# A change to a kernel

A Trainium2 kernel in raw Bass. Each change is traced through the code before it is run; then its result is given, and at the end why.

## The inputs

From the reference program:

~~~python
kernel_name = 'mk_decoder_preln_d2_seqx_r4_e7abf7'
~~~

The reference program's inputs, by name, type and shape:

~~~text
x: float32 [4, 512, 512]
ctx_1024: float32 [4, 512, 256]
L0_attn_in_proj_w: float32 [2048, 512]
L0_attn_conv_w: float32 [1024, 4]
L0_attn_conv_b: float32 [1024]
L0_attn_x_proj_w: float32 [160, 1024]
L0_attn_dt_ln_w: float32 [128]
L0_attn_B_ln_w: float32 [16]
L0_attn_C_ln_w: float32 [16]
L0_attn_dt_proj_w: float32 [1024, 128]
L0_attn_dt_bias: float32 [1024]
L0_attn_A_log: float32 [1024, 16]
L0_attn_D_skip: float32 [1024]
L0_attn_out_proj_w: float32 [512, 1024]
L0_xattn_Wq: float32 [512, 2048]
L0_xattn_Wk: float32 [256, 2048]
L0_xattn_Wv: float32 [256, 2048]
L0_xattn_Wo: float32 [2048, 512]
L0_xattn_gq: float32 [128]
L0_xattn_gk: float32 [128]
L0_ffn_gate_w: float32 [8, 512]
L0_ffn_W: float32 [512, 512]
L0_ffn_atoms: float32 [64, 4096]
L0_ffn_expert_atom_weights: float32 [8, 64]
L0_ffn_importance: float32 [8, 4096]
L0_ffn_mask_idx: int32 [4096]
L1_attn_Wq: float32 [512, 512]
L1_attn_Wk: float32 [512, 512]
L1_attn_Wv: float32 [512, 512]
L1_attn_Wo: float32 [512, 512]
L1_xattn_Wq: float32 [512, 512]
L1_xattn_bq: float32 [512]
L1_xattn_Wk: float32 [256, 512]
L1_xattn_bk: float32 [512]
L1_xattn_Wv: float32 [256, 512]
L1_xattn_bv: float32 [512]
L1_xattn_Wkv_dca: float32 [256, 1024]
L1_xattn_bkv_dca: float32 [1024]
L1_xattn_qn_w: float32 [32]
L1_xattn_qn_b: float32 [32]
L1_xattn_kn_w: float32 [32]
L1_xattn_kn_b: float32 [32]
L1_xattn_kn_dca_w: float32 [32]
L1_xattn_kn_dca_b: float32 [32]
L1_xattn_Wo: float32 [512, 512]
L1_xattn_bo: float32 [512]
L1_ffn_gate_w: float32 [12, 512]
L1_ffn_w1: float32 [12, 64, 512]
L1_ffn_w2: float32 [12, 512, 64]
L1_ffn_w3: float32 [12, 64, 512]
~~~

## The kernel

This version passes the check below. Parts that the changes do not touch are left out, as marked.

~~~python
import math
from contextlib import ExitStack, contextmanager
import numpy as np
import concourse.bass as bass
from concourse import mybir
F32 = mybir.dt.float32
BF16 = mybir.dt.bfloat16
I32 = mybir.dt.int32
U32 = mybir.dt.uint32
ALU = mybir.AluOpType
ACT = mybir.ActivationFunctionType
AX_X = mybir.AxisListType.X
ABSMAX = bass.bass_isa.ReduceOp.absmax
ds = bass.ds
P = 128
NB = 4
S = 512
H = 512
T = NB * S
TT = S // P
HC = H // P
# ... lines 22 to 24 left out
def section(nc, *names):
    with ExitStack() as ctx:
        sems = [ctx.enter_context(nc.semaphore(n, num=FIRST_SEM + k)) for k, n in enumerate(names)]
        with nc.Block() as block:
            yield (block, *sems)
        nc.all_engine_barrier(sems_to_clear=range(FIRST_SEM, FIRST_SEM + len(names)))
class Order:
    def __init__(self, eng, sem):
        self.eng, self.sem, self.n = eng, sem, 0
    def after(self, ins):
        ins.then_inc(self.sem, 1)
        self.n += 1
        self.eng.wait_ge(self.sem, self.n)
def flat(ap):
    return ap.rearrange("p a n -> p (a n)")
def spread(ap, n):
    return ap.unsqueeze(1).broadcast_to([ap.shape[0], n, ap.shape[1]])
def along(ap, n):
    return ap.unsqueeze(2).broadcast_to([ap.shape[0], ap.shape[1], n])
# ... lines 44 to 46 left out
    for _ in range(4):
        own.after(dve.tensor_tensor(t, r, r, ALU.mult))
        own.after(dve.scalar_tensor_tensor(out=t, in0=t, scalar=-0.5, in1=v, op0=ALU.mult, op1=ALU.mult))
        own.after(dve.scalar_tensor_tensor(out=r, in0=t, scalar=1.5, in1=r, op0=ALU.add, op1=ALU.mult))
# ... lines 51 to 53 left out
        def _(pool):
            pool.memset(ident[:], 0.0).then_inc(s_pool, 1)
            pool.wait_ge(s_pool, 1)
            pool.affine_select(out=ident[:], in_=ident[:], compare_op=ALU.not_equal, fill=1.0, base=0,
                               pattern=[[-1, P]], channel_multiplier=1).then_inc(s_pool, 1)
        @block.vector
        def _(dve):
            dve.wait_ge(s_pool, 2)
            dve.tensor_copy(identb[:], ident[:])
def norm_all(nc, tag, xa, xT, ident, quant=None, loads=(), rows=None, gate=None):
    NT, R = NB * TT, 4
    RX = NT if rows is not None else R
    GR = 1 if quant is not None else 2
# ... lines 67 to 72 left out
        ps = ctx.enter_context(nc.psum_tensor(f"nps_{tag}", [P, R, H], F32))
# ... lines 74 to 160 left out
CT = DIN // P
# ... lines 162 to 171 left out
        def sb(name, shape, dt, c=ctx):
            return c.enter_context(nc.sbuf_tensor(name, shape, dt))
# ... lines 174 to 184 left out
        sel = sb("sel", [2 * NS, 2 * NS, P], BF16)
# ... lines 186 to 216 left out
            def _(sp):
                sp.dma_start(cw[:], A["conv_w"]).then_inc(s_ld, 16)
                sp.dma_start(cb[:], A["conv_b"]).then_inc(s_ld, 16)
                sp.dma_start(dtb[:], A["dt_bias"]).then_inc(s_ld, 16)
                sp.dma_start(dsk[:], A["D_skip"]).then_inc(s_ld, 16)
                sp.dma_start(alog[:], A["A_log"]).then_inc(s_ld, 16)
                sp.wait_ge(s_ld, 80)
# ... lines 224 to 238 left out
            def _(pool):
                pool.memset(sel[:], 0.0).then_inc(s_pool, 1)
                pool.wait_ge(s_pool, 1)
                pool.affine_select(out=sel[:], in_=sel[:], compare_op=ALU.not_equal, fill=1.0, base=0,
                                   pattern=[[-1, 2 * NS], [0, P]], channel_multiplier=1)
                pool.wait_ge(s_mx, 1)
                pool.partition_all_reduce(mxa[:], mx[:], P, ABSMAX).then_inc(s_mxa, 1)
# ... lines 246 to 294 left out
        ps = ctx.enter_context(nc.psum_tensor("ip_ps", [P, 2, NB * S], F32))
# ... lines 296 to 299 left out
            def _(pool):
                pool.memset(hs[:, :, :, 0:PAD], 0.0)
# ... lines 302 to 361 left out
        def sb(name, shape, dt):
            return ctx.enter_context(nc.sbuf_tensor(name, shape, dt))
        ps = ctx.enter_context(nc.psum_tensor("xp_ps", [P, TT, 512], F32))
# ... lines 365 to 372 left out
        parts = ((0, RK), (RK, NS), (RK + NS, NS))
# ... lines 374 to 445 left out
        def sb(name, shape, dt):
            return ctx.enter_context(nc.sbuf_tensor(name, shape, dt))
# ... lines 448 to 458 left out
            def _(dve):
                dve.memset(lift[:, 0:1], 128.0 - MAGIC)
                dve.memset(lift[:, 1:2], 255.0)
                dve.tensor_scalar(dsk[:], dsk[:], 1.0 / (S_U * S_B * S_C), None, ALU.mult)
# ... lines 463 to 511 left out
        def _(pool):
            for j in range(CT):
                pool.wait_ge(s_l, j + 1)
                pool.wait_ge(s_ln, j + 1)
                pool.tensor_tensor(dt[:, j, :], dt[:, j, :], w[:, j % 2, :], ALU.add).then_inc(s_lp, 1)
# ... lines 517 to 544 left out
    table, locu, tot, cell, old, new, s_gather, s_scatter = rmw
# ... lines 546 to 553 left out
        def _(sp):
            for k in range(TPT):
                sp.wait_ge(s_scatter, (step + k + 1) * 16)
                sp.sem_inc(s_go, 1)
# ... lines 558 to 676 left out
        ps = ctx.enter_context(nc.psum_tensor("op_ps", [P, 8, H], F32))
        with section(nc, "op_mm", "op_out", *(f"op_x{b}" for b in range(NB))) as (block, s_mm, s_out, *s_x):
            @block.sync
            def _(sp):
                for b in range(NB):
                    sp.dma_start(xa[:, b * TT:(b + 1) * TT, :], x_dram[:, b * TT:(b + 1) * TT, :]).then_inc(s_x[b], 16)
                for b in range(NB):
                    sp.wait_ge(s_x[b], 16)
# ... lines 685 to 694 left out
            def _(dve):
                for t in range(NB * TT):
                    if t % TT == 0:
                        dve.wait_ge(s_x[t // TT], 16)
                    dve.wait_ge(s_mm, t + 1)
                    dve.scalar_tensor_tensor(out=xa[:, t, :], in0=ps[:, t % 8, :], scalar=kk[:, W_OUT:W_OUT + 1],
                                             in1=xa[:, t, :], op0=ALU.mult, op1=ALU.add).then_inc(s_out, 1)
# ... lines 702 to 707 left out
        def sb(name, shape, dt=F32):
            return ctx.enter_context(nc.sbuf_tensor(name, shape, dt))
        xT = sb("c0_xT", [P, HC, T])
# ... lines 711 to 716 left out
        ones = sb("c0_ones", [P, 1])
# ... lines 718 to 726 left out
        sm = sb("c0_sm", [P, 12, TT])
# ... lines 728 to 732 left out
        ps = ctx.enter_context(nc.psum_tensor("c0_ps", [P, 8, S], F32))
# ... lines 734 to 736 left out
            def _(dve):
                dve.memset(ones[:], 1.0)
                dve.tensor_tensor(gqk[:], g2[:, 0:1], g2[:, 1:2], ALU.mult)
# ... lines 740 to 886 left out
NE0, NATOM, NSP = 8, 64, 4096
ST = NSP // P
CELLS = H * H
def sparse_table(nc, A, locu, tot, ident, loads):
    with ExitStack() as ctx:
        def sb(name, shape, dt=F32):
            return ctx.enter_context(nc.sbuf_tensor(name, shape, dt))
# ... lines 894 to 901 left out
        row = sb("sp_row", [P, ST], I32)
# ... lines 903 to 907 left out
        low = sb("sp_low", [P, ST, P])
# ... lines 909 to 913 left out
        with section(nc, "sp_ld", "sp_ldw", "sp_mx", "sp_e", "sp_awn", "sp_tr", "sp_awT", "sp_del", "sp_sig",
# ... lines 915 to 928 left out
            def _(pool):
                pool.iota(spare[:], pattern=[[0, 1]], base=CELLS, channel_multiplier=1,
                          allow_small_or_imprecise_dtypes=True).then_inc(s_sp, 1)
                pool.wait_ge(s_eq, 1)
                pool.affine_select(out=low[:], in_=eq[:], compare_op=ALU.is_gt, fill=0.0, base=0,
                                   pattern=[[0, ST], [-1, P]], channel_multiplier=1).then_inc(s_low, 1)
            @block.scalar
            def _(act):
                act.wait_ge(s_ld, 80)
                act.activation(imp[:], imp[:], ACT.Sigmoid).then_inc(s_sig, 1)
                act.wait_ge(s_mx, 1)
                act.activation(ae[:], aw[:], ACT.Exp, bias=am[:, 1:2], accum_out=am[:, 2:3]).then_inc(s_e, 1)
# ... lines 941 to 954 left out
            def _(dve):
# ... lines 956 to 963 left out
                dve.tensor_tensor(eq[:], along(idxf[:], P), idxb[:].rearrange("p (i q) -> p i q", q=P),
                                  ALU.is_equal).then_inc(s_eq, 1)
# ... lines 966 to 969 left out
                dve.wait_ge(s_tr, 1)
# ... lines 971 to 975 left out
                dve.wait_ge(s_low, 1)
                own.after(dve.tensor_reduce(cnt[:], low[:], AX_X, ALU.add))
                own.after(dve.tensor_scalar(cnt[:], cnt[:], 0.0, None, ALU.is_gt))
                dve.wait_ge(s_sp, 1)
                own.after(dve.tensor_scalar(tmp[:], locf[:], spare[:], -1.0, ALU.subtract, ALU.mult))
                own.after(dve.tensor_tensor(tmp[:], tmp[:], cnt[:], ALU.mult))
                own.after(dve.tensor_tensor(locf[:], locf[:], tmp[:], ALU.add))
# ... lines 983 to 1004 stand in the diff
        yt = sb("e0_yt", [P, YR, H])
        gy = sb("e0_gy", [P, GR, H])
        lg = sb("e0_lg", [P, NTT, NE0])
        top = sb("e0_top", [P, NTT, 8])
        ti = sb("e0_ti", [P, NTT, 8], U32)
        tf = sb("e0_tf", [P, NTT, 8])
        it = sb("e0_it", [P, NTT, NE0])
        rw = sb("e0_rw", [P, 4, NTT])
        M = sb("e0_M", [P, NA, NE0])
        pre = sb("e0_pre", [P, NE0, NA])
        tot = sb("e0_tot", [P, NE0, NA])
        keep = sb("e0_keep", [P, NE0, NA])
        pos = sb("e0_pos", [P, NA, NE0])
        tri = sb("e0_tri", [P, P])
        ones = sb("e0_ones", [P, P])
        ex = sb("e0_ex", [P, 4, NE0])
        exi = sb("e0_exi", [P, NE0], I32)
        tile_f = sb("e0_tile_f", [P, TL])
        slot_f = sb("e0_slot_f", [P, P])
        token = sb("e0_token", [P, 2, NTT])
        te = sb("e0_te", [P, TL, NE0])
        tef = sb("e0_tef", [P, TL])
        tei = sb("e0_tei", [P, TL], I32)
# ... lines 1028 to 1052 stand in the diff
                for q in range(YR):
                    sp.wait_ge(s_st[q], 16 * len(range(q, TL, YR)))
            @block.gpsimd
            def _(pool):
                own = Order(pool, s_ownp)
                pool.iota(it[:], pattern=[[0, NTT], [1, NE0]], base=0, channel_multiplier=0,
                          allow_small_or_imprecise_dtypes=True)
                pool.iota(slot_f[:], pattern=[[1, P]], base=0, channel_multiplier=0,
                          allow_small_or_imprecise_dtypes=True)
                pool.iota(tile_f[:], pattern=[[1, TL]], base=0, channel_multiplier=0,
                          allow_small_or_imprecise_dtypes=True)
                pool.iota(token[:], pattern=[[0, 2], [P, NTT]], base=0, channel_multiplier=1,
                          allow_small_or_imprecise_dtypes=True)
                pool.memset(ones[:], 1.0)
                pool.memset(tri[:], 0.0)
                own.after(pool.memset(keep[:], 1.0))
# ... lines 1069 to 1080 stand in the diff
                                            bass.IndirectOffsetOnAxis(ap=ids[:, i:i + 1], axis=0)
                                            ).then_inc(s_x[i % XR], 16)
                pool.wait_ge(s_row, 1)
                for q in range(YR):
                    pool.wait_ge(s_st[q], 16 * len(range(q, TL, YR)))
                for n in range(NA):
                    j, k = divmod(n, 2)
                    if n >= GR:
                        pool.wait_ge(s_out, n - GR + 1)
                    a = k * NTT + j
                    pool.indirect_dma_start(gy[:, n % GR, :], None, parts,
                                            bass.IndirectOffsetOnAxis(ap=row_u[:, a:a + 1], axis=0)
                                            ).then_inc(s_g[n % GR], 16)
            @block.tensor
            def _(pe):
                pe.wait_ge(s_it, 1)
                pe.wait_ge(s_M, 1)
# ... lines 1098 to 1103 left out
                def turned(i):
# ... lines 1105 to 1111 left out
                for i in range(TL):
                    if i + 1 < TL:
                        turned(i + 1)
                    pe.wait_ge(s_xe, i + 1)
                    pe.wait_ge(s_de, i + 1)
                    if i >= 2:
                        pe.wait_ge(s_ye, i - 1)
# ... lines 1119 to 1121 left out
                    ins.then_inc(s_y, 1)
            @block.scalar
            def _(act):
                act.wait_ge(s_df, 1)
                act.activation(rw[:, 1, :], rw[:, 0, :], ACT.Exp).then_inc(s_e2, 1)
                act.wait_ge(s_tei, 1)
                act.wait_ge(s_dw, HC)
                for i in range(TL):
# ... lines 1130 to 1139 stand in the diff
                own.after(dve.tensor_scalar(lg[:].rearrange("p j e -> p (j e)"), lps[:, 0:NTT * NE0], -50.0, 50.0,
                                            ALU.max, ALU.min))
                for j in range(NTT):
                    ins = dve.max(top[:, j, :], lg[:, j, :])
                own.after(ins)
                for j in range(NTT):
# ... lines 1146 to 1148 left out
                dve.wait_ge(s_it, 1)
                for k in range(2):
                    ins = dve.tensor_tensor(M[:, k * NTT:(k + 1) * NTT, :], it[:], along(tf[:, :, k], NE0), ALU.is_equal)
                ins.then_inc(s_M, 1)
                dve.tensor_tensor(rw[:, 0, :], top[:, :, 1], top[:, :, 0], ALU.subtract).then_inc(s_df, 1)
                dve.wait_ge(s_cum, 1)
# ... lines 1155 to 1174 left out
                for q in range(4):
                    lo, hi = q * NA // 4, (q + 1) * NA // 4
# ... lines 1177 to 1189 left out
                def turned(i):
                    dve.wait_ge(s_xT, i + 1)
                    if i >= 2:
                        dve.wait_ge(s_y, i - 1)
                    dve.tensor_copy(xsT[:, i % 2], xps[:, i % 2]).then_inc(s_xe, 1)
# ... lines 1195 to 1212 left out
        def sb(name, shape, dt=F32):
            return ctx.enter_context(nc.sbuf_tensor(name, shape, dt))
        w = {n: sb(f"a1_{n}", [P, HC, H]) for n in ("wq", "wk", "wv", "wo")}
        xT = sb("a1_xT", [P, HC, T])
        xs = sb("a1_xs", [P, HC, S])
# ... lines 1218 to 1223 left out
        sm = sb("a1_sm", [P, 4, HC])
# ... lines 1225 to 1322 left out
        def sb(name, shape, dt=F32, c=ctx):
            return c.enter_context(nc.sbuf_tensor(name, shape, dt))
        wo = sb("c1_wo", [P, HC, H])
        xT = sb("c1_xT", [P, HC, T])
# ... lines 1327 to 1352 left out
    ps = ctx.enter_context(nc.psum_tensor("q1_ps", [P, 8, S], F32))
# ... lines 1354 to 1488 left out
def heads1(nc, qT, kT, v, wo, xa, ident, ctx):
    RING = 4
    ps = ctx.enter_context(nc.psum_tensor("h1_ps", [P, 8, S], F32))
# ... lines 1492 to 1495 left out
    sm = ctx.enter_context(nc.sbuf_tensor("h1_sm", [P, RING, 4, 2, 2], F32))
# ... lines 1497 to 1512 left out
    with section(nc, "h1_S", "h1_bias", "h1_exp", "h1_rl", "h1_pd", "h1_T", "h1_ea", "h1_O", "h1_Oe", "h1_Y", "h1_ye",
# ... lines 1514 to 1593 left out
        def _(dve):
            own = Order(dve, s_own)
            def added(b, j, bank):
                dve.wait_ge(s_Y, b * TT + j + 1)
                xt = xa[:, b * TT + j, :]
                dve.tensor_tensor(xt, ps[:, bank, :], xt, ALU.add).then_inc(s_ye, 1)
            for s in range(N + 3):
                if s < N:
# ... lines 1602 to 1606 left out
                    dve.tensor_scalar(sm[:, q, 1, 0, :], sm[:, q, 0, 0, :], -scale, None, ALU.mult).then_inc(s_bias, 1)
                if 1 <= s <= N:
# ... lines 1609 to 1611 left out
                    dve.reciprocal(sm[:, q, 3].rearrange("p a i -> p (a i)"),
                                   sm[:, q, 2].rearrange("p a i -> p (a i)")).then_inc(s_rl, 1)
# ... lines 1614 to 1617 left out
                    x = pr[:, q, :, MAIN:S]
                    dve.tensor_tensor(x, x, along(sm[:, q, 3, 1, :], DCA), ALU.mult).then_inc(s_pd, 1)
                if s >= 3 and finished(s - 3):
                    added(*finished(s - 3), YB)
            for j in range(TT):
# ... lines 1623 to 1801 stand in the diff
    rows = nc.dram_tensor("token_rows", (T, H), F32, kind="Internal").ap()
    parts = nc.dram_tensor("expert_rows", ((2 * T // P + NE0 - 1) * P, H), F32, kind="Internal").ap()
    with ExitStack() as ctx:
        ident = ctx.enter_context(nc.sbuf_tensor("ident", [P, P], F32))
        identb = ctx.enter_context(nc.sbuf_tensor("identb", [P, P], BF16))
        constants(nc, ident, identb)
        locu = ctx.enter_context(nc.sbuf_tensor("locu", [P, ST], U32))
        tot = ctx.enter_context(nc.sbuf_tensor("tot", [P, ST, NE0], F32))
        cell = ctx.enter_context(nc.sbuf_tensor("cell", [P, TPT], U32))
        old = ctx.enter_context(nc.sbuf_tensor("old", [P, 2, NE0], F32))
        new = ctx.enter_context(nc.sbuf_tensor("new", [P, 2, NE0], F32))
        s_gather = ctx.enter_context(nc.semaphore("table_gather"))
        s_scatter = ctx.enter_context(nc.semaphore("table_scatter"))
        rmw = (table, locu, tot, cell, old, new, s_gather, s_scatter)
        assert NB * CT == ST
        xa = ctx.enter_context(nc.sbuf_tensor("xa", [P, NB * TT, H], F32))
        with ExitStack() as c2:
            u = c2.enter_context(nc.sbuf_tensor("u", [P, CT, T], BF16))
            gate = c2.enter_context(nc.sbuf_tensor("gate", [P, CT, T], BF16))
# ... lines 1821 to 1828 left out
                (raw_out.rearrange("p (c n) -> p c n", c=CT), A["out_proj_wT"].rearrange("(c p) n -> p c n", p=P)),
                (xa[:], x_dram)])
            with section(nc, "zero_own") as (block, s_zero):
                @block.gpsimd
                def _(pool):
# ... lines 1834 to 1843 stand in the diff
    d = {"x": i["x"]}
    for n in ("in_proj_w", "x_proj_w", "dt_proj_w", "out_proj_w"):
        d[n + "T"] = c(i["L0_attn_" + n].T)
    for n in ("conv_b", "dt_bias", "D_skip"):
        d[n] = c(i["L0_attn_" + n].reshape(CT, P).T)
# ... lines 1849 to 1872 left out
    d["c1_wkv"] = c(np.stack([k, v, kd, vd]).reshape(4, KC, P, H).transpose(2, 0, 1, 3))
    d["c1_bk"], d["c1_bv"] = (c(x) for x in apart(np.concatenate([i["L1_xattn_bk"], i["L1_xattn_bv"]])))
    d["c1_bkd"], d["c1_bvd"] = c(i["L1_xattn_bkv_dca"][:H]), c(i["L1_xattn_bkv_dca"][H:])
    for n, m in (("wq", "Wq"), ("wo", "Wo"), ("bq", "bq"), ("bo", "bo")):
        d["c1_" + n] = i["L1_xattn_" + m]
# ... lines 1878 to 1886 stand in the diff
    from concourse.bass_utils import run_bass_kernel_spmd as _run
    nc = _bacc.Bacc("TRN2", target_bir_lowering=False, num_devices=1)
    arrays, A = {}, {}
    for name, a in _laid_out(inputs).items():
        arrays[f"in_{name}_dram"] = a
        A[name] = nc.dram_tensor(f"in_{name}_dram", a.shape, mybir.dt.from_np(a.dtype), kind="ExternalInput").ap()
# ... lines 1893 to 1896 left out
~~~

## The check

Each version is built for the chip and then run in the instruction-level simulator with its race detector on. The run must end, and the outputs must be finite and agree with the reference within bounds. A version can fail by a data race, a semaphore race, a deadlock, NaN or inf, wrong values, a read of memory that it has not written, or a refusal by the build. The simulator fills memory that was never written with NaN and refuses most reads of bytes that still belong to an earlier tile.

## Change 1, to the kernel above

~~~diff
--- before.py
+++ after.py
@@ -983,22 +983,27 @@
                 dve.tensor_copy(locu[:], locf[:])
                 dve.wait_ge(s_tot, 1)
                 dve.tensor_copy(tot[:].rearrange("p i e -> p (i e)"), ip[:, 2, 0:ST * NE0])
-XR, YR, GR = 4, 3, 6
-def experts0(nc, A, table, rows, parts, xa, ident):
+XR, YR, GR = 4, 3, 8
+def experts0(nc, A, table, rows, parts, xa, ident, held):
     NTT = NB * TT
     NA = 2 * NTT
     TL = 2 * T // P + NE0 - 1
     with ExitStack() as ctx:
         def sb(name, shape, dt=F32):
             return ctx.enter_context(nc.sbuf_tensor(name, shape, dt))
+        s_x = [held.enter_context(nc.semaphore(f"e0_x{q}")) for q in range(XR)]
+        s_g = [held.enter_context(nc.semaphore(f"e0_g{q}")) for q in range(GR)]
         gw = sb("e0_gw", [P, HC, NE0])
         wT = sb("e0_wT", [P, HC, H])
+        raw = sb("e0_raw", [P, 2, H * NE0])
+        chunk = [table[c * P * H:(c + 1) * P * H, :].rearrange("(p r) e -> p (r e)", p=P) for c in range(HC)]
         lps = ctx.enter_context(nc.psum_tensor("e0_lps", [P, S], F32))
         with ExitStack() as c2:
             xT = c2.enter_context(nc.sbuf_tensor("e0_xT", [P, HC, T], F32))
-            norm_all(nc, "e0", xa, xT, ident, loads=[(wT[:], A["e0_wT"].rearrange("(c p) n -> p c n", p=P))],
+            norm_all(nc, "e0", xa, xT, ident, loads=[(wT[:], A["e0_wT"].rearrange("(c p) n -> p c n", p=P)),
+                                                      *((raw[:, c, :], chunk[c]) for c in range(2))],
                      rows=rows, gate=(gw, A["e0_gwT"].rearrange("(c p) e -> p c e", p=P), lps))
-        d = sb("e0_d", [P, HC, H * NE0])
+        d = sb("e0_d", [P, HC, NE0, H])
         de = sb("e0_de", [P, 2, HC, H])
         xs = sb("e0_xs", [P, XR, H])
         xsT = sb("e0_xsT", [P, 2, HC, P])
@@ -1028,25 +1033,24 @@
         dst = sb("e0_dst", [P, 3, NA])
         dsi = sb("e0_dsi", [P, 3, NA], I32)
         row_u = sb("e0_row", [P, NA], U32)
-        low = sb("e0_low", [P, NA, P])
+        low = flat(gy[:]).rearrange("p (a q) -> p a q", q=P)
         high = sb("e0_high", [P, NA, TL])
         ids = sb("e0_ids", [P, TL], U32)
         cum = ctx.enter_context(nc.psum_tensor("e0_cum", [P, 2, NA * NE0], F32))
         lst = ctx.enter_context(nc.psum_tensor("e0_lst", [P, TL], F32))
         xps = ctx.enter_context(nc.psum_tensor("e0_xps", [P, 2, HC, P], F32))
         yps = ctx.enter_context(nc.psum_tensor("e0_yps", [P, 2, H], F32))
-        with section(nc, "e0_it", "e0_d", "e0_dw", "e0_M", "e0_cum", "e0_df", "e0_e2", "e0_rw", "e0_tei", "e0_low", "e0_lst",
+        with section(nc, "e0_it", "e0_d2", "e0_d3", "e0_dw", "e0_M", "e0_cum", "e0_df", "e0_e2", "e0_rw", "e0_tei", "e0_low", "e0_lst",
                      "e0_ids", "e0_row", "e0_xT", "e0_xe", "e0_de", "e0_y", "e0_ye", "e0_out", "e0_own", "e0_ownp",
-                     *(f"e0_x{q}" for q in range(XR)), *(f"e0_st{q}" for q in range(YR)),
-                     *(f"e0_g{q}" for q in range(GR))) as (
-                block, s_it, s_d, s_dw, s_M, s_cum, s_df, s_e2, s_rw, s_tei, s_low, s_lst, s_ids, s_row, s_xT, s_xe, s_de, s_y,
-                s_ye, s_out, s_own, s_ownp, *rings):
-            s_x, s_st, s_g = rings[:XR], rings[XR:XR + YR], rings[XR + YR:]
+                     *(f"e0_st{q}" for q in range(YR))) as (
+                block, s_it, s_d2, s_d3, s_dw, s_M, s_cum, s_df, s_e2, s_rw, s_tei, s_low, s_lst, s_ids, s_row, s_xT, s_xe, s_de, s_y,
+                s_ye, s_out, s_own, s_ownp, *s_st):
+            s_d = (s_d2, s_d3)
             @block.sync
             def _(sp):
-                for c in range(HC):
-                    sp.dma_start(d[:, c, :], table[c * P * H:(c + 1) * P * H, :].rearrange("(p r) e -> p (r e)", p=P)
-                                 ).then_inc(s_d, 16)
+                for c in range(2, HC):
+                    sp.wait_ge(s_dw, c - 1)
+                    sp.dma_start(raw[:, c % 2, :], chunk[c]).then_inc(s_d[c - 2], 16)
                 for i in range(TL):
                     sp.wait_ge(s_ye, i + 1)
                     sp.dma_start(parts[i * P:(i + 1) * P, :], yt[:, i % YR, :]).then_inc(s_st[i % YR], 16)
@@ -1069,12 +1073,17 @@
                 pool.memset(keep[:, :, 0:1], 0.0)
                 pool.affine_select(out=tri[:], in_=tri[:], compare_op=ALU.is_ge, fill=-1.0, base=0, pattern=[[1, P]],
                                    channel_multiplier=-1).then_inc(s_it, 1)
-                pool.wait_ge(s_d, 16 * HC)
-                for c in range(HC):
-                    cells = d[:, c, :].rearrange("p (r e) -> p r e", e=NE0)
-                    pool.tensor_tensor(cells, cells, along(wT[:, c, :], NE0), ALU.add).then_inc(s_dw, 1)
+                def weights(c):
+                    if c >= 2:
+                        pool.wait_ge(s_d[c - 2], 16)
+                    pool.tensor_tensor(d[:, c], raw[:, c % 2, :].rearrange("p (r e) -> p e r", e=NE0),
+                                       spread(wT[:, c, :], NE0), ALU.add).then_inc(s_dw, 1)
+                for c in range(HC - 1):
+                    weights(c)
                 pool.wait_ge(s_ids, 1)
                 for i in range(TL):
+                    if i == XR:
+                        weights(HC - 1)
                     if i >= XR:
                         pool.wait_ge(s_xT, i - XR + 1)
                     pool.indirect_dma_start(xs[:, i % XR, :], None, rows,
@@ -1130,10 +1139,8 @@
                     e = act.value_load(tei[0:1, i:i + 1], min_val=0, max_val=NE0 - 1)
                     if i >= 2:
                         act.wait_ge(s_y, i - 1)
-                    for c in range(HC):
-                        src = d[:, c, :].rearrange("p (r e) -> p r e", e=NE0)[:, :, ds(e, 1)].rearrange("p r a -> p (r a)")
-                        ins = act.activation(de[:, i % 2, c, :], src, ACT.Copy)
-                    ins.then_inc(s_de, 1)
+                    act.activation(de[:, i % 2], d[:, :, ds(e, 1), :].rearrange("p c a r -> p (c a) r"),
+                                   ACT.Copy).then_inc(s_de, 1)
             @block.vector
             def _(dve):
                 own = Order(dve, s_own)
@@ -1623,179 +1630,258 @@
                 added(NB - 1, j, YB - j % 2 * 4)
 NE1, FE, SLOTS = 12, 64, 2
 CAP = math.ceil(T / NE1 * 1.25)
-FT = NE1 * FE // P
+HALF = CAP // 2
 NTT = NB * TT
-def experts1(nc, A, xa, out, ident):
+XR1, YR1 = 6, 4
+def experts1(nc, A, rows, parts, xa, out, ident, held):
+    NA = SLOTS * NTT
+    TL = 2 * NE1
+    assert CAP == 2 * HALF and HALF <= P
     with ExitStack() as ctx:
-        def sb(name, shape, dt=F32, c=ctx):
-            return c.enter_context(nc.sbuf_tensor(name, shape, dt))
-        xT = sb("e1_xT", [P, HC, T])
+        def sb(name, shape, dt=F32):
+            return ctx.enter_context(nc.sbuf_tensor(name, shape, dt))
+        s_x = [held.enter_context(nc.semaphore(f"e1_x{q}")) for q in range(XR1)]
+        s_g = [held.enter_context(nc.semaphore(f"e1_g{q}")) for q in range(GR)]
         gw = sb("e1_gw", [P, HC, NE1])
-        w1 = sb("e1_w1", [P, HC, NE1 * FE])
-        w3 = sb("e1_w3", [P, HC, NE1 * FE])
-        w2 = sb("e1_w2", [P, FT, H])
-        WT = sb("e1_WT", [NE1, T])
-        sel = sb("e1_sel", [NE1, FT, P])
-        norm_all(nc, "e1", xa, xT, ident, loads=[
-            (gw[:], A["e1_gwT"].rearrange("(c p) e -> p c e", p=P)), (w1[:], A["e1_w1T"].rearrange("(c p) n -> p c n", p=P)),
-            (w3[:], A["e1_w3T"].rearrange("(c p) n -> p c n", p=P)), (w2[:], A["e1_w2T"].rearrange("(c p) n -> p c n", p=P))])
+        w13 = sb("e1_w13", [P, HC, NE1, 2 * FE])
+        w2 = sb("e1_w2", [FE, NE1, H])
+        lps = ctx.enter_context(nc.psum_tensor("e1_lps", [P, S], F32))
         with ExitStack() as c2:
-            route1(nc, gw, WT, sel, xT, ident, c2)
-        ps = ctx.enter_context(nc.psum_tensor("e1_ps", [P, 8, S], F32))
-        bs = sb("e1_b", [P, 2, S])
-        ab = sb("e1_ab", [P, 2, S])
-        hh = sb("e1_h", [P, 2, S])
-        hw = sb("e1_hw", [P, FT, S])
-        with nc.Fori(0, NB) as g:
-            with section(nc, "f1_a", "f1_b", "f1_w", "f1_bs", "f1_ab", "f1_h", "f1_hw", "f1_y", "f1_ye", "f1_out") as (
-                    block, s_a, s_b, s_w, s_bs, s_ab, s_h, s_hw, s_y, s_ye, s_out):
-                @block.sync
-                def _(sp):
-                    for j in range(TT):
-                        sp.wait_ge(s_ye, j + 1)
-                        sp.dma_start(out[:, ds(g * TT + j, 1), :], xa[:, ds(g * TT + j, 1), :]).then_inc(s_out, 16)
-                    sp.wait_ge(s_out, 16 * TT)
-                @block.tensor
-                def _(pe):
-                    for f in range(FT):
-                        if f >= 2:
-                            pe.wait_ge(s_hw, f - 1)
-                        for bank, w, sig in ((0, w1, s_a), (2, w3, s_b)):
-                            for c in range(HC):
-                                ins = pe.matmul(ps[:, bank + f % 2, :], w[:, c, f * P:(f + 1) * P],
-                                                xT[:, c, ds(g * S, S)], start=(c == 0), stop=(c == HC - 1))
-                            ins.then_inc(sig, 1)
-                        pe.matmul(ps[:, 4 + f % 2, :], sel[:, f, :], WT[:, ds(g * S, S)], start=True,
-                                  stop=True).then_inc(s_w, 1)
-                    pe.wait_ge(s_hw, FT)
-                    for j in range(TT):
-                        if j >= 2:
-                            pe.wait_ge(s_ye, j - 1)
-                        for f in range(FT):
-                            ins = pe.matmul(ps[:, 6 + j % 2, :], hw[:, f, j * P:(j + 1) * P], w2[:, f, :],
-                                            start=(f == 0), stop=(f == FT - 1))
-                        ins.then_inc(s_y, 1)
-                @block.scalar
-                def _(act):
-                    for f in range(FT):
-                        act.wait_ge(s_b, f + 1)
-                        act.activation(bs[:, f % 2, :], ps[:, 2 + f % 2, :], ACT.Copy).then_inc(s_bs, 1)
-                        act.wait_ge(s_ab, f + 1)
-                        act.activation(hh[:, f % 2, :], ab[:, f % 2, :], ACT.Silu).then_inc(s_h, 1)
-                @block.vector
-                def _(dve):
-                    for f in range(FT):
-                        dve.wait_ge(s_bs, f + 1)
-                        dve.wait_ge(s_a, f + 1)
-                        dve.tensor_tensor(ab[:, f % 2, :], ps[:, f % 2, :], bs[:, f % 2, :], ALU.mult).then_inc(s_ab, 1)
-                        dve.wait_ge(s_h, f + 1)
-                        dve.wait_ge(s_w, f + 1)
-                        dve.tensor_tensor(hw[:, f, :], ps[:, 4 + f % 2, :], hh[:, f % 2, :], ALU.mult).then_inc(s_hw, 1)
-                    for j in range(TT):
-                        dve.wait_ge(s_y, j + 1)
-                        xt = flat(xa[:, ds(g * TT + j, 1), :])
-                        dve.tensor_tensor(xt, ps[:, 6 + j % 2, :], xt, ALU.add).then_inc(s_ye, 1)
-def route1(nc, gw, WT, sel, xT, ident, ctx):
-    def sb(name, shape, dt=F32):
-        return ctx.enter_context(nc.sbuf_tensor(name, shape, dt))
-    lg = sb("r1_lg", [P, NTT, NE1])
-    ex = sb("r1_ex", [P, NTT, NE1])
-    sm = sb("r1_sm", [P, 6, NTT])
-    top = sb("r1_top", [P, NTT, 8])
-    ti = sb("r1_ti", [P, NTT, 8], U32)
-    tf = sb("r1_tf", [P, NTT, 8])
-    it = sb("r1_it", [P, NTT, NE1])
-    M = sb("r1_M", [P, SLOTS * NTT, NE1])
-    pre = sb("r1_pre", [P, 2, SLOTS * NTT, NE1])
-    pos = sb("r1_pos", [P, SLOTS * NTT, NE1])
-    W = sb("r1_W", [P, NTT, NE1])
-    tri = sb("r1_tri", [P, P])
-    ones = sb("r1_ones", [P, P])
-    ps = ctx.enter_context(nc.psum_tensor("r1_ps", [P, 7, S], F32))
-    n_all = SLOTS * NTT * NE1
-    with section(nc, "r1_lg", "r1_cen", "r1_ex", "r1_it", "r1_tri", "r1_M", "r1_cum", "r1_W", "r1_tr",
-                 "r1_own", "r1_ownp") as (
-            block, s_lg, s_cen, s_ex, s_it, s_tri, s_M, s_cum, s_W, s_tr, s_own, s_ownp):
-        @block.gpsimd
-        def _(pool):
-            own = Order(pool, s_ownp)
-            pool.iota(it[:], pattern=[[0, NTT], [1, NE1]], base=0, channel_multiplier=0,
-                      allow_small_or_imprecise_dtypes=True).then_inc(s_it, 1)
-            pool.memset(ones[:], 1.0)
-            pool.memset(tri[:], 1.0)
-            pool.memset(pre[:, 0, 0, :], 0.0)
-            own.after(pool.memset(sel[:], 0.0))
-            pool.affine_select(out=tri[:], in_=tri[:], compare_op=ALU.is_ge, fill=0.0, base=0, pattern=[[1, P]],
-                               channel_multiplier=-1).then_inc(s_tri, 1)
-            for half in range(2):
-                v = sel[:, :, half * FE:(half + 1) * FE]
-                ins = pool.affine_select(out=v, in_=v, compare_op=ALU.not_equal, fill=1.0, base=-half,
-                                         pattern=[[-2, FT], [0, FE]], channel_multiplier=1)
-            own.after(ins)
-        @block.tensor
-        def _(pe):
-            for j in range(NTT):
-                for c in range(HC):
-                    ins = pe.matmul(ps[:, 0, j * NE1:(j + 1) * NE1], xT[:, c, j * P:(j + 1) * P], gw[:, c, :],
-                                    start=(c == 0), stop=(c == HC - 1))
-            ins.then_inc(s_lg, 1)
-            pe.wait_ge(s_M, 1)
-            pe.wait_ge(s_tri, 1)
-            pe.matmul(ps[:, 1, 0:n_all], ones[:], M[:].rearrange("p a e -> p (a e)"), start=True, stop=True)
-            pe.matmul(ps[:, 2, 0:n_all], tri[:], M[:].rearrange("p a e -> p (a e)"), start=True, stop=True).then_inc(s_cum, 1)
-            pe.wait_ge(s_W, 1)
-            for j in range(NTT):
-                ins = pe.transpose(ps[0:NE1, 3 + j // 4, j % 4 * P:(j % 4 + 1) * P], W[:, j, :], ident[:])
-            ins.then_inc(s_tr, 1)
-        @block.scalar
-        def _(act):
-            act.wait_ge(s_cen, 1)
-            act.activation(ex[:], lg[:], ACT.Exp).then_inc(s_ex, 1)
-            act.wait_ge(s_tr, 1)
-            act.activation(WT[:].rearrange("e (a t) -> e a t", t=S), ps[0:NE1, 3:7, :], ACT.Copy)
-        @block.vector
-        def _(dve):
-            own = Order(dve, s_own)
-            dve.wait_ge(s_lg, 1)
-            own.after(dve.tensor_copy(lg[:].rearrange("p j e -> p (j e)"), ps[:, 0, 0:NTT * NE1]))
-            own.after(dve.tensor_reduce(sm[:, 0, :], lg[:], AX_X, ALU.max))
-            dve.tensor_tensor(lg[:], lg[:], along(sm[:, 0, :], NE1), ALU.subtract).then_inc(s_cen, 1)
-            dve.wait_ge(s_ex, 1)
-            own.after(dve.tensor_reduce(sm[:, 1, :], ex[:], AX_X, ALU.add))
-            own.after(dve.reciprocal(sm[:, 2, :], sm[:, 1, :]))
-            own.after(dve.tensor_tensor(ex[:], ex[:], along(sm[:, 2, :], NE1), ALU.mult))
-            for j in range(NTT):
-                ins = dve.max(top[:, j, :], ex[:, j, :])
-            own.after(ins)
-            for j in range(NTT):
-                ins = dve.max_index(ti[:, j, :], top[:, j, :], ex[:, j, :])
-            own.after(ins)
-            own.after(dve.tensor_copy(tf[:], ti[:]))
-            own.after(dve.tensor_tensor(sm[:, 3, :], top[:, :, 0], top[:, :, 1], ALU.add))
-            own.after(dve.reciprocal(sm[:, 3, :], sm[:, 3, :]))
-            for k in range(SLOTS):
-                dve.tensor_tensor(sm[:, 4 + k, :], top[:, :, k], sm[:, 3, :], ALU.mult)
-            dve.wait_ge(s_it, 1)
-            for k in range(SLOTS):
-                ins = dve.tensor_tensor(M[:, k * NTT:(k + 1) * NTT, :], it[:], along(tf[:, :, k], NE1), ALU.is_equal)
-            ins.then_inc(s_M, 1)
-            dve.wait_ge(s_tri, 1)
-            dve.wait_ge(s_cum, 1)
-            own.after(dve.tensor_copy(pre[:, 0, 1:, :].rearrange("p a e -> p (a e)"), ps[:, 1, 0:n_all - NE1]))
-            d, cur = 1, 0
-            while d < SLOTS * NTT:
-                dve.tensor_copy(pre[:, 1 - cur, 0:d, :], pre[:, cur, 0:d, :])
-                own.after(dve.tensor_tensor(pre[:, 1 - cur, d:, :], pre[:, cur, d:, :], pre[:, cur, 0:SLOTS * NTT - d, :], ALU.add))
-                d, cur = 2 * d, 1 - cur
-            own.after(dve.tensor_tensor(pos[:].rearrange("p a e -> p (a e)"), ps[:, 2, 0:n_all],
-                                        pre[:, cur].rearrange("p a e -> p (a e)"), ALU.add))
-            own.after(dve.scalar_tensor_tensor(out=M[:], in0=pos[:], scalar=float(CAP), in1=M[:], op0=ALU.is_le,
-                                               op1=ALU.mult))
-            for k in range(SLOTS):
-                m = M[:, k * NTT:(k + 1) * NTT, :]
-                ins = dve.tensor_tensor(m, m, along(sm[:, 4 + k, :], NE1), ALU.mult)
-            own.after(ins)
-            dve.tensor_tensor(W[:], M[:, 0:NTT, :], M[:, NTT:2 * NTT, :], ALU.add).then_inc(s_W, 1)
+            xT = c2.enter_context(nc.sbuf_tensor("e1_xT", [P, HC, T], F32))
+            norm_all(nc, "e1", xa, xT, ident, loads=[(w13[:], A["e1_w13"]), (w2[:], A["e1_w2"])],
+                     rows=rows, gate=(gw, A["e1_gwT"].rearrange("(c p) e -> p c e", p=P), lps))
+        xs = sb("e1_xs", [P, XR1, H])
+        xsT = sb("e1_xsT", [P, 2, 2, 2, CAP])
+        bs = sb("e1_bs", [FE, 2, CAP])
+        ab = sb("e1_ab", [FE, 2, CAP])
+        hT = sb("e1_hT", [FE, 2, CAP])
+        yt = sb("e1_yt", [P, YR1, H])
+        gy = sb("e1_gy", [P, GR, H])
+        lg = sb("e1_lg", [P, NTT, NE1])
+        ex = sb("e1_ex", [P, NTT, NE1])
+        sm = sb("e1_sm", [P, 4, NTT])
+        w = sb("e1_w", [P, SLOTS, NTT])
+        top = sb("e1_top", [P, NTT, 8])
+        ti = sb("e1_ti", [P, NTT, 8], U32)
+        tf = sb("e1_tf", [P, NTT, 8])
+        it = sb("e1_it", [P, NTT, NE1])
+        M = sb("e1_M", [P, NA, NE1])
+        tot = sb("e1_tot", [P, NE1, NA])
+        pre = sb("e1_pre", [P, NE1, NA])
+        keep = sb("e1_keep", [P, NE1, NA])
+        pos = sb("e1_pos", [P, NA, NE1])
+        tri = sb("e1_tri", [P, P])
+        ones = sb("e1_ones", [P, P])
+        tile_f = sb("e1_tile_f", [P, TL])
+        slot_f = sb("e1_slot_f", [P, HALF])
+        token = sb("e1_token", [P, SLOTS, NTT])
+        dst = sb("e1_dst", [P, 8, SLOTS, NTT])
+        row_u = sb("e1_row", [P, NA], U32)
+        low = sb("e1_low", [P, NA, HALF])
+        high = sb("e1_high", [P, NA, TL])
+        ids = sb("e1_ids", [P, TL], U32)
+        ps = ctx.enter_context(nc.psum_tensor("e1_ps", [P, 7, S], F32))
+        cum = ps[:, 5:7, 0:NA * NE1]
+        lst = ps[0:HALF, 4, 0:TL]
+        def turned_ps(e):
+            return ps[:, 2 * (e % 2):2 * (e % 2) + 2, 0:2 * CAP].rearrange("p a (c t) -> p a c t", c=2)
+        def hidden_ps(e):
+            return lps[:, 0:CAP] if e % 2 else ps[:, 4, 0:CAP]
+        with section(nc, "e1_it", "e1_cen", "e1_exs", "e1_M", "e1_cum", "e1_low", "e1_lst", "e1_ids", "e1_row", "e1_xT", "e1_xe",
+                     "e1_h", "e1_bs", "e1_ab", "e1_hT", "e1_y", "e1_ya", "e1_yd", "e1_cmb", "e1_out", "e1_own", "e1_ownp",
+                     *(f"e1_st{q}" for q in range(YR1))) as (
+                block, s_it, s_cen, s_ex, s_M, s_cum, s_low, s_lst, s_ids, s_row, s_xT, s_xe, s_h, s_bs, s_ab, s_hT, s_y, s_ya,
+                s_yd, s_cmb, s_out, s_own, s_ownp, *s_st):
+            @block.sync
+            def _(sp):
+                for t in range(TL):
+                    sp.wait_ge(s_ya if t % 2 else s_yd, t // 2 + 1)
+                    sp.dma_start(parts[t * HALF:(t + 1) * HALF, :], yt[0:HALF, t % YR1, :]).then_inc(s_st[t % YR1], 16)
+                for j in range(NTT):
+                    sp.wait_ge(s_cmb, SLOTS * (j + 1))
+                    sp.dma_start(out[:, j, :], xa[:, j, :]).then_inc(s_out, 16)
+                sp.wait_ge(s_out, 16 * NTT)
+            @block.gpsimd
+            def _(pool):
+                own = Order(pool, s_ownp)
+                pool.iota(it[:], pattern=[[0, NTT], [1, NE1]], base=0, channel_multiplier=0,
+                          allow_small_or_imprecise_dtypes=True)
+                pool.iota(slot_f[:], pattern=[[1, HALF]], base=0, channel_multiplier=0,
+                          allow_small_or_imprecise_dtypes=True)
+                pool.iota(tile_f[:], pattern=[[1, TL]], base=0, channel_multiplier=0,
+                          allow_small_or_imprecise_dtypes=True)
+                pool.iota(token[:], pattern=[[0, SLOTS], [P, NTT]], base=0, channel_multiplier=1,
+                          allow_small_or_imprecise_dtypes=True)
+                pool.memset(ones[:], 1.0)
+                pool.memset(tri[:], 0.0)
+                own.after(pool.memset(keep[:], 1.0))
+                pool.memset(keep[:, :, 0:1], 0.0)
+                pool.affine_select(out=tri[:], in_=tri[:], compare_op=ALU.is_ge, fill=-1.0, base=0, pattern=[[1, P]],
+                                   channel_multiplier=-1).then_inc(s_it, 1)
+                pool.wait_ge(s_ids, 1)
+                for t in range(TL):
+                    if t >= XR1:
+                        pool.wait_ge(s_xT, t - XR1 + 1)
+                    pool.indirect_dma_start(xs[0:HALF, t % XR1, :], None, rows,
+                                            bass.IndirectOffsetOnAxis(ap=ids[0:HALF, t:t + 1], axis=0)
+                                            ).then_inc(s_x[t % XR1], 16)
+                pool.wait_ge(s_row, 1)
+                for q in range(YR1):
+                    pool.wait_ge(s_st[q], 16 * len(range(q, TL, YR1)))
+                for n in range(NA):
+                    j, k = divmod(n, SLOTS)
+                    if n >= GR:
+                        pool.wait_ge(s_cmb, n - GR + 1)
+                    a = k * NTT + j
+                    pool.indirect_dma_start(gy[:, n % GR, :], None, parts,
+                                            bass.IndirectOffsetOnAxis(ap=row_u[:, a:a + 1], axis=0)
+                                            ).then_inc(s_g[n % GR], 16)
+            @block.tensor
+            def _(pe):
+                pe.wait_ge(s_it, 1)
+                pe.wait_ge(s_M, 1)
+                pe.matmul(cum[:, 0, :], ones[:], M[:].rearrange("p a e -> p (a e)"), start=True, stop=True)
+                pe.matmul(cum[:, 1, :], tri[:], M[:].rearrange("p a e -> p (a e)"), start=True, stop=True).then_inc(s_cum, 1)
+                for a in range(NA):
+                    pe.wait_ge(s_low, a * 4 // NA + 1)
+                    ins = pe.matmul(lst, low[:, a, :], high[:, a, :], start=(a == 0), stop=(a == NA - 1))
+                ins.then_inc(s_lst, 1)
+                def turned(e):
+                    if e >= 2:
+                        pe.wait_ge(s_xe, e - 1)
+                    for h in range(2):
+                        t = 2 * e + h
+                        pe.wait_ge(s_x[t % XR1], 16 * (t // XR1 + 1))
+                        for c in range(HC):
+                            ins = pe.transpose(turned_ps(e)[:, c // 2, c % 2, h * HALF:(h + 1) * HALF],
+                                               xs[0:HALF, t % XR1, c * P:(c + 1) * P], ident[0:HALF, 0:HALF])
+                        ins.then_inc(s_xT, 1)
+                def hidden(e):
+                    pe.wait_ge(s_xe, e + 1)
+                    if e >= 2:
+                        pe.wait_ge(s_ab, e - 1)
+                    for c in range(HC):
+                        ins = pe.matmul(hidden_ps(e), w13[:, c, e, :], xsT[:, e % 2, c // 2, c % 2, :], start=(c == 0),
+                                        stop=(c == HC - 1))
+                    ins.then_inc(s_h, 1)
+                def outputs(e):
+                    pe.wait_ge(s_hT, e + 1)
+                    for h in range(2):
+                        if e:
+                            pe.wait_ge(s_ya if h else s_yd, e)
+                        pe.matmul(ps[0:HALF, 5 + h, :], hT[:, e % 2, h * HALF:(h + 1) * HALF], w2[:, e, :], start=True,
+                                  stop=True).then_inc(s_y, 1)
+                turned(0)
+                for e in range(NE1 + 1):
+                    if e + 1 < NE1:
+                        turned(e + 1)
+                    if e < NE1:
+                        hidden(e)
+                    if e:
+                        outputs(e - 1)
+            @block.scalar
+            def _(act):
+                act.wait_ge(s_cen, 1)
+                act.activation(ex[:], lg[:], ACT.Exp).then_inc(s_ex, 1)
+                for e in range(NE1 + 1):
+                    if e < NE1:
+                        act.wait_ge(s_h, e + 1)
+                        if e >= 2:
+                            act.wait_ge(s_ab, e - 1)
+                        act.activation(bs[:, e % 2, :], hidden_ps(e)[FE:2 * FE, :], ACT.Copy).then_inc(s_bs, 1)
+                        act.wait_ge(s_ab, e + 1)
+                        if e >= 2:
+                            act.wait_ge(s_y, 2 * (e - 1))
+                        act.activation(hT[:, e % 2, :], ab[:, e % 2, :], ACT.Silu).then_inc(s_hT, 1)
+                    if e:
+                        t = 2 * (e - 1) + 1
+                        act.wait_ge(s_y, t + 1)
+                        if t >= YR1:
+                            act.wait_ge(s_st[t % YR1], 16 * (t // YR1))
+                        act.activation(yt[0:HALF, t % YR1, :], ps[0:HALF, 6, :], ACT.Copy).then_inc(s_ya, 1)
+            @block.vector
+            def _(dve):
+                own = Order(dve, s_own)
+                own.after(dve.tensor_copy(lg[:].rearrange("p j e -> p (j e)"), lps[:, 0:NTT * NE1]))
+                own.after(dve.tensor_reduce(sm[:, 0, :], lg[:], AX_X, ALU.max))
+                dve.tensor_tensor(lg[:], lg[:], along(sm[:, 0, :], NE1), ALU.subtract).then_inc(s_cen, 1)
+                dve.wait_ge(s_ex, 1)
+                own.after(dve.tensor_reduce(sm[:, 1, :], ex[:], AX_X, ALU.add))
+                own.after(dve.reciprocal(sm[:, 2, :], sm[:, 1, :]))
+                own.after(dve.tensor_tensor(ex[:], ex[:], along(sm[:, 2, :], NE1), ALU.mult))
+                for j in range(NTT):
+                    ins = dve.max(top[:, j, :], ex[:, j, :])
+                own.after(ins)
+                for j in range(NTT):
+                    ins = dve.max_index(ti[:, j, :], top[:, j, :], ex[:, j, :])
+                own.after(ins)
+                own.after(dve.tensor_copy(tf[:], ti[:]))
+                dve.wait_ge(s_it, 1)
+                for k in range(SLOTS):
+                    ins = dve.tensor_tensor(M[:, k * NTT:(k + 1) * NTT, :], it[:], along(tf[:, :, k], NE1), ALU.is_equal)
+                ins.then_inc(s_M, 1)
+                own.after(dve.tensor_tensor(sm[:, 3, :], top[:, :, 0], top[:, :, 1], ALU.add))
+                own.after(dve.reciprocal(sm[:, 3, :], sm[:, 3, :]))
+                own.after(dve.tensor_tensor(w[:], top[:, :, 0:SLOTS].rearrange("p j k -> p k j"),
+                                            spread(sm[:, 3, :], SLOTS), ALU.mult))
+                dve.wait_ge(s_cum, 1)
+                own.after(dve.tensor_copy(tot[:], cum[:, 0, :].rearrange("p (a e) -> p e a", e=NE1)))
+                own.after(dve.tensor_tensor_scan(pre[:].rearrange("p e a -> p (e a)"), keep[:].rearrange("p e a -> p (e a)"),
+                                                 tot[:].rearrange("p e a -> p (e a)"), 0.0, ALU.mult, ALU.add))
+                own.after(dve.tensor_tensor(pos[:], cum[:, 1, :].rearrange("p (a e) -> p a e", e=NE1),
+                                            pre[:].rearrange("p e a -> p a e"), ALU.add))
+                own.after(dve.tensor_tensor(pos[:], pos[:], M[:], ALU.mult))
+                rank, over, half, first, hi, lo, row, expert = (dst[:, i] for i in range(8))
+                own.after(dve.tensor_reduce(rank.rearrange("p k j -> p (k j)"), pos[:], AX_X, ALU.add))
+                dve.tensor_copy(expert, tf[:, :, 0:SLOTS].rearrange("p j k -> p k j"))
+                dve.tensor_scalar(over, rank, float(CAP), None, ALU.is_gt)
+                dve.tensor_scalar(first, rank, -1.0, None, ALU.add)
+                own.after(dve.tensor_scalar(half, rank, float(HALF), None, ALU.is_gt))
+                dve.scalar_tensor_tensor(out=hi, in0=expert, scalar=2.0, in1=half, op0=ALU.mult, op1=ALU.add)
+                own.after(dve.scalar_tensor_tensor(out=lo, in0=half, scalar=-float(HALF), in1=first, op0=ALU.mult,
+                                                   op1=ALU.add))
+                own.after(dve.scalar_tensor_tensor(out=lo, in0=over, scalar=2.0 * T, in1=lo, op0=ALU.mult, op1=ALU.add))
+                hi, lo, number = (x.rearrange("p k j -> p (k j)") for x in (hi, lo, token[:]))
+                own.after(dve.tensor_tensor(high[:], spread(tile_f[:], NA), along(hi, TL), ALU.is_equal))
+                own.after(dve.tensor_tensor(high[:], high[:], along(number, TL), ALU.mult))
+                for q in range(4):
+                    a, z = q * NA // 4, (q + 1) * NA // 4
+                    dve.tensor_tensor(low[:, a:z, :], spread(slot_f[:], z - a), along(lo[:, a:z], HALF),
+                                      ALU.is_equal).then_inc(s_low, 1)
+                dve.scalar_tensor_tensor(out=row, in0=expert, scalar=float(CAP), in1=first, op0=ALU.mult, op1=ALU.add)
+                own.after(dve.tensor_scalar(over, over, -1.0, 1.0, ALU.mult, ALU.add))
+                dve.tensor_tensor(w[:], w[:], over, ALU.mult)
+                own.after(dve.tensor_tensor(row, row, over, ALU.mult))
+                dve.tensor_copy(row_u[:], row.rearrange("p k j -> p (k j)")).then_inc(s_row, 1)
+                dve.wait_ge(s_lst, 1)
+                dve.tensor_copy(ids[0:HALF, :], lst).then_inc(s_ids, 1)
+                def turned(e):
+                    dve.wait_ge(s_xT, 2 * (e + 1))
+                    if e >= 2:
+                        dve.wait_ge(s_h, e - 1)
+                    dve.tensor_copy(xsT[:, e % 2], turned_ps(e)).then_inc(s_xe, 1)
+                turned(0)
+                for e in range(NE1 + 1):
+                    if e + 1 < NE1:
+                        turned(e + 1)
+                    if e < NE1:
+                        dve.wait_ge(s_bs, e + 1)
+                        if e >= 2:
+                            dve.wait_ge(s_hT, e - 1)
+                        dve.tensor_tensor(ab[:, e % 2, :], hidden_ps(e)[0:FE, :], bs[:, e % 2, :], ALU.mult).then_inc(s_ab, 1)
+                    if e:
+                        t = 2 * (e - 1)
+                        dve.wait_ge(s_y, t + 1)
+                        if t >= YR1:
+                            dve.wait_ge(s_st[t % YR1], 16 * (t // YR1))
+                        dve.tensor_copy(yt[0:HALF, t % YR1, :], ps[0:HALF, 5, :]).then_inc(s_yd, 1)
+                for n in range(NA):
+                    j, k = divmod(n, SLOTS)
+                    dve.wait_ge(s_g[n % GR], 16 * (n // GR + 1))
+                    if k:
+                        dve.wait_ge(s_cmb, n)
+                    dve.scalar_tensor_tensor(out=xa[:, j, :], in0=gy[:, n % GR, :], scalar=w[:, k, j:j + 1],
+                                             in1=xa[:, j, :], op0=ALU.mult, op1=ALU.add).then_inc(s_cmb, 1)
 def program(nc, A, out):
     x_dram = A["x"].rearrange("b (j p) c -> p (b j) c", p=P)
     table = nc.dram_tensor("sparse_table", (CELLS + P, NE0), F32, kind="Internal").ap()
@@ -1834,10 +1920,10 @@
                     pool.memset(zero[:], 0.0)
             mamba(nc, A, x_dram, xa, u, gate, owq, dtq, zero, rmw, ident, identb)
         cross0(nc, A, xa, ident)
-        experts0(nc, A, table, rows, parts, xa, ident)
+        experts0(nc, A, table, rows, parts, xa, ident, ctx)
         attn1(nc, A, xa, ident)
         cross1(nc, A, xa, ident)
-        experts1(nc, A, xa, out.rearrange("b (j p) c -> p (b j) c", p=P), ident)
+        experts1(nc, A, rows, parts, xa, out.rearrange("b (j p) c -> p (b j) c", p=P), ident, ctx)
 def _laid_out(inputs):
     i = {k: np.asarray(v) for k, v in inputs.items()}
     c = np.ascontiguousarray
@@ -1878,9 +1964,9 @@
     d["c1_aff"] = c(np.stack([np.tile(i["L1_xattn_" + n], HG) for n in ("qn_w", "qn_b", "kn_w", "kn_b", "kn_dca_w",
                                                                         "kn_dca_b")], axis=1))
     d["e1_gwT"] = c(i["L1_ffn_gate_w"].T)
-    d["e1_w1T"] = c(i["L1_ffn_w1"].reshape(NE1 * FE, H).T)
-    d["e1_w3T"] = c(i["L1_ffn_w3"].reshape(NE1 * FE, H).T)
-    d["e1_w2T"] = c(i["L1_ffn_w2"].transpose(0, 2, 1).reshape(NE1 * FE, H))
+    w13 = np.concatenate([i["L1_ffn_w1"], i["L1_ffn_w3"]], axis=1)
+    d["e1_w13"] = c(w13.reshape(NE1, 2 * FE, HC, P).transpose(3, 2, 0, 1))
+    d["e1_w2"] = c(i["L1_ffn_w2"].transpose(2, 0, 1))
     return d
 def kernel(**inputs):
     import concourse.bacc as _bacc
~~~

### Trace

1. Hunks in order.
 - `experts0` head: `GR` goes from 6 to 8, `s_x` and `s_g` move to `held`, `raw` [P,2,4096] is added and loaded by `norm_all`, and `d` becomes [P,HC,NE0,H].
 - `experts0` section: `low` becomes a view of `gy`; `s_d` splits into two; `sp` loads chunks 2 and 3 through `raw`.
 - Pool: `weights(c)`, with the last call at `i == XR`.
 - ACT: one copy into `de` per tile.
 - `experts1`: dense compute is replaced by gather, per-expert matmuls and combine. It uses `rows`, `parts`, 8 PSUM banks and new semaphores.
 - `program` and `_laid_out`: arguments, and `e1_w13`, `e1_w2`.

2. Are the unpackings consistent? In `experts0`, 22 names from `e0_it` to `e0_ownp` precede the `st` ring and 22 variables precede `*s_st`, in the same order. In `experts1`, `e1_it` to `e1_ownp` is 22 against 22. The held rings have distinct names and each function runs once, so counts starting at zero suffice. How automatic numbers relate to `FIRST_SEM` stands in omitted lines.

3. SBUF of `experts0`, in bytes per partition.
 - Outer: ident 512, identb 256, locu 128, tot 1024, old and new 128, xa 32768, giving 34816 plus `cell` (4·TPT, small).
 - Large tiles: gw 128, wT 8192, raw 32768, d 65536, de 16384, xs 8192, xsT 4096, yt 6144, gy 16384, giving 157824.
 - Small tiles: lg/top/ti/tf/it 2560, rw 256, M/pre/tot/keep/pos 5120, tri/ones 1024, ex/exi 160, tile_f 156, slot_f 512, token 128, te 1248, tef/tei 312, dst/dsi 768, row 128, high 4992, ids 156, giving 17520.
 - The total is 210160 plus `cell`. The Trainium skill's SBUF page gives about 208 KiB usable, 212992. Roughly 2.8 KB remains, so it fits narrowly. A separate 16384-byte `low` would not have fitted; the alias pays for `raw`.

4. Is the alias `low`/`gy` safe? `gy` holds 8·512 = 4096 elements and `low` 32·128 = 4096. PE reads `low` for `lst`. The first write to `gy` follows `pool.wait_ge(s_row, 1)` and the waits on every `s_st`. Those stores follow `s_ye`, which follows `s_y`, which PE raises after the `lst` matmuls. The reuse is ordered.

5. The `raw` ring. Chunks 0 and 1 arrive in `norm_all`, which already accepts several loads and whose sections end in a barrier. Pool runs `weights(0)`, making `s_dw` 1; `sp` then loads chunk 2 into slot 0 (`wait_ge(s_dw, c - 1)` = 1). `weights(1)` gives 2 and chunk 3 goes into slot 1. `weights(2)` waits `s_d[0]` and `weights(3)` waits `s_d[1]`, each 16 from a single DMA. Can the late `weights(3)` stall? It stands after gathers 0..3, and chunk 3 needs only `s_dw` 2. ACT waits `s_dw` 4 and nothing Pool needs before that call comes from ACT's copies, so there is no cycle.

6. Operands there: `d[:, c]` is [P,8,512], the view `p e r` is [P,8,512], and `spread(wT)` is [P,8,512], all in SBUF, so GpSimd may touch them. ACT's `p c a r -> p (c a) r` merges a size-1 axis, leaving [P,4,512] against `de[:, i % 2]`. One `s_de` increment still arrives per tile. The table values match the old layout.

7. `experts1` shapes. CAP = ceil(213.33) = 214, HALF = 107, TL = 24, NA = 32. `parts` needs 24·107 = 2568 rows of 4992. `ps` is 7 banks and `lps` 1, total 8; the norm's 4 banks with `lps` come earlier. Its `cum` rows are 384 wide, `turned_ps` rows 428, and hidden 214, all within 512. Whether the omitted gate code in `norm_all` takes the expert count from `gw` cannot be read; the new call passes a [P,HC,12] tensor.

8. Routing values. `tri` is -1 where the column is below the partition, else 0, so `cum[1]` is minus the later tokens' count; added to the inclusive scan `pre` it gives inclusive rank in order a = k·16+j, the old order. `keep` is zero at a = 0, restarting each expert. For rank 1, lo = 0, hi = 2e, row = e·214. For rank 108, half = 1, lo = 0, hi = 2e+1, row = e·214+107, exactly tile 2e+1's first row. For rank 215, lo gains 4096 and matches no slot, and the weight and row become 0. Empty slots get id 0, a valid row. All values are exact small integers.

9. DVE dependences there: `expert`, `over` and `first` precede an `own.after` on `half`; ScalarE/VectorE queues are strict FIFO, and that later completion is waited. `hi` is covered by the wait on `lo`. `high` is awaited before `s_low` is raised. `over` is inverted after its last reader was awaited, and `w` is awaited through the following `row` operation.

10. PSUM reuse. Bank 4 holds `lst`; `hidden(0)` waits `s_xe` 1, behind the `ids` copy. `lps` for `hidden(1)` is behind `s_M`, which follows the logits copy. Banks 5 and 6 held `cum`; `outputs(0)` waits `s_hT` 1, far after DVE read them. `turned(2)` waits `s_xe` 1 before reusing banks 0-1. `hidden(2)` waits `s_ab` 1, after both ACT and DVE read bank 4. `outputs(e)` waits `s_yd` or `s_ya` at e per bank. Does `start` of one transpose harm its neighbours? The PSUM page states that it clears bits, not data, and nothing accumulates among them.

11. SBUF rings, at e = 2: `xsT` waits `s_h` 1, `bs` waits `s_ab` 1, `ab` waits `s_hT` 1, `hT` waits `s_y` 2 (both halves of expert 0). For t = 4, `yt` waits `s_st[0]` 16. For t = 6, `xs` waits `s_xT` 1 and PE waits `s_x[0]` 32. Each but PE's awaits precisely the old contents' last reader.

12. Cycle check. At iteration e PE does turned(e+1), hidden(e), outputs(e-1); DVE turned(e+1), ab(e), even y(e-1); ACT bs(e), hT(e), odd y(e-1). DVE's turned(e+1) needs hidden(e-1), already issued. ACT's hT(e) needs ab(e), which DVE reaches before y(e-1), and outputs(e-2), from PE's earlier iteration. At e = 12 only outputs(11) remains: ACT waits `s_y` 24 and DVE 23, and both arrive. `sp` stores in t order, with independent producers. No cycle closes.

13. Legality. The transposes take [107,128] with a 107-square identity into [128,107]. Output matmuls take [64,107] and [64,512]. ACT reads PSUM partitions 64..127 into SBUF 0..63, starting on a quadrant; DVE takes one PSUM input and one SBUF input from partition 0. `w13` joins w1 then w3 on axis 1 and its reshape gives [P,HC,12,128]; `w2` becomes [64,12,512]. The old Silu of the product is kept.

14. Combine. For n = 8 the gather waits `s_cmb` 1 and DVE waits `s_g[0]` 32. For k = 1, `wait_ge(s_cmb, n)` orders the two adds on `xa[:, j]`. The store waits 2(j+1); `sp` ends at 256, the full sum. Gathers of `parts` wait for all six stores per ring slot.

15. The riskiest new access is `gy` over `low`, closed by the `s_st` waits; the narrowest margin is the SBUF sum, with about 2.8 KB left. The omitted gate lines of `norm_all` and the semaphore numbering are the remaining doubt. No fault appears in the printed lines, so a pass is forecast.

Verdict before the run: it passes the check (chance of passing: 80 in 100).

### Result

The version passed the check. It also gave the right result on a Trainium2 chip.

## Why change 1 passed

A near version was refused by the build:

~~~text
AssertionError: ran out of SBUF while allocating tensor e0_low (dt.float32[128, 32, 128]); need 16384B, have 11872B (base=217472, top=229344)
  line 1980, in kernel: program(nc, A, out)
  line 1923, in program: experts0(nc, A, table, rows, parts, xa, ident, ctx)
  line 1036, in experts0: low = sb("e0_low", [P, NA, P])
  line 993, in sb: return ctx.enter_context(nc.sbuf_tensor(name, shape, dt))
~~~

From that version to this one:

~~~diff
--- before.py
+++ after.py
@@ -984,5 +984,5 @@
                 dve.wait_ge(s_tot, 1)
                 dve.tensor_copy(tot[:].rearrange("p i e -> p (i e)"), ip[:, 2, 0:ST * NE0])
-XR, YR, GR = 4, 3, 6
+XR, YR, GR = 4, 3, 8
 def experts0(nc, A, table, rows, parts, xa, ident, held):
     NTT = NB * TT
@@ -1034,5 +1034,5 @@
         dsi = sb("e0_dsi", [P, 3, NA], I32)
         row_u = sb("e0_row", [P, NA], U32)
-        low = sb("e0_low", [P, NA, P])
+        low = flat(gy[:]).rearrange("p (a q) -> p a q", q=P)
         high = sb("e0_high", [P, NA, TL])
         ids = sb("e0_ids", [P, TL], U32)
~~~

The tightest place of the change is SBUF in `experts0`. The near version kept `GR` at 6 and gave `low` its own tensor. The message puts the base at 217472 and the top at 229344, so 11872 bytes remain where `low` needs 32·128·4 = 16384: short by 4512, with `high` (4992) and `ids` (156) still to come.

The change makes `low` a view, `flat(gy[:]).rearrange("p (a q) -> p a q", q=P)`, and raises `GR` to 8. Eight slots of 512 elements are exactly the 4096 that `low` needs; six would give 3072. `gy` grows by 4096 bytes, and the separate 16384 vanish: 217472 + 4096 + 4992 + 156 = 226716, leaving 2628 before any padding. The deciding rule, capacity, comes from the message.

Sharing the bytes is safe by order, though the `lst` matmuls of `experts0` and the instructions that raise its `s_ye` stand in left-out lines and are inferred from the names. PE reads `low` in the `lst` matmuls. Pool's gathers into `gy` come only after `pool.wait_ge(s_row, 1)` and `pool.wait_ge(s_st[q], 16 * len(range(q, TL, YR)))` for every `q`. Each counted store waited for `s_ye`, whose tiles follow `s_y`, raised by PE after those matmuls. A run without these waits: not run.

The trace in hindsight. The forecast was right. Steps 3 and 4 decided it: the byte sum with the alias, and the `s_st` waits that order `gy` after `low`. Step 3's "Roughly 2.8 KB remains", repeated in step 15, is false: the message gives 229344 − 217472 − 4096 − 5148 = 2628 bytes, before padding. Its verdict that the tensors fit narrowly, and that a separate `low` would not, stands. The pass settles for this run the doubts on semaphore numbering and on the gate lines of `norm_all`, both of which rested on left-out lines (steps 2 and 7).

To carry over. When a scratch tensor is turned into a view of a later ring to save SBUF, check that the ring's slots hold at least the view's elements, re-add the bytes with the enlarged ring, and find the wait or barrier that puts the ring's first write after the scratch's last read.
